# A change to a kernel

A Trainium2 kernel in raw Bass. Each change is traced through the code before it is run; then its result is given, and at the end why.

## The inputs

The reference program's inputs, by name, type and shape:

~~~text
x: float32 [8, 512, 256]
ctx_512: float32 [8, 1024, 128]
L0_attn_conv_w: float32 [256, 1, 3, 3]
L0_attn_pe_w: float32 [256, 256]
L0_attn_qkv_w: float32 [768, 256]
L0_attn_out_w: float32 [256, 256]
L0_xattn_Wk: float32 [256, 256]
L0_xattn_bk: float32 [256]
L0_xattn_Wq: float32 [256, 256]
L0_xattn_bq: float32 [256]
L0_xattn_Wv: float32 [256, 256]
L0_xattn_bv: float32 [256]
L0_xattn_Wck: float32 [128, 256]
L0_xattn_bck: float32 [256]
L0_xattn_Wcq: float32 [256, 256]
L0_xattn_bcq: float32 [256]
L0_xattn_Wcv: float32 [128, 256]
L0_xattn_bcv: float32 [256]
L0_xattn_Wp: float32 [256, 256]
L0_xattn_bp: float32 [256]
L0_ffn_signatures_raw: float32 [64, 256]
L0_ffn_knot_values: float32 [8]
L0_ffn_temperature: float32 [1]
L0_ffn_compress_w1: float32 [256, 64]
L0_ffn_compress_b1: float32 [64]
L0_ffn_compress_w2: float32 [64, 2]
L0_ffn_compress_b2: float32 [2]
L0_ffn_spline_w1: float32 [64, 2, 16]
L0_ffn_spline_b1: float32 [64, 16]
L0_ffn_spline_w2: float32 [64, 16, 1]
L0_ffn_spline_b2: float32 [64, 1]
L0_ffn_directions: float32 [64, 256]
L0_ffn_norm_gamma: float32 [256]
L0_ffn_norm_beta: float32 [256]
L0_ffn_output_scale: float32 [1]
~~~

## The kernel

This version passes the check below. Parts that the changes do not touch are left out, as marked.

~~~python
import concourse.bass as bass
from concourse import mybir
from collections import namedtuple
from contextlib import ExitStack
class Steps:
    def __init__(self, sem, per_batch, b):
        self.sem, self.per_batch, self.b, self.n = sem, per_batch, b, 0
    def mark(self, instruction):
        instruction.then_inc(self.sem, 1)
        self.n += 1
    def wait(self, engine):
        engine.wait_ge(self.sem, self.b * self.per_batch + self.n)
    def end(self):
        assert self.n == self.per_batch, (self.n, self.per_batch)
def decoder_layer(nc, x, xT, ctxT, conv_w, peT, qkT, vT, outT, Wk, bk, Wq, bq, Wv, bv, Wck, bck, Wcq, bcq,
# ... lines 16 to 21 left out
    AX = mybir.AxisListType
    B, S, D = x.shape
    CC, SC = ctxT.shape[1:]
    H, HD, P = 16, 16, 128
    KD = D // P
    NT = S // P
    NC = SC // P
    RH = S // H
    TILES = signatures.shape[0]
# ... lines 31 to 34 left out
    SCALE = 1.0 / HD ** 0.5
    GW, GH = 32, 4
    HG = H // GH
# ... lines 38 to 46 left out
    SELF, CROSS = 0, 1
# ... lines 48 to 50 left out
    ALL_SCORES = HG * STEPS * GH
    ALL_STEPS = HG * STEPS
    RING, EXP_RING = 4, 4
    BURST = 4
# ... lines 55 to 62 stand in the diff
    ACT_NORMS = [h < BY_DMA and h not in (9, 11, 13) for h in range(H)]
    DVE_TILES = [NT - a for a in ACT_NORMS]
    DVE_PER_BATCH, ACT_PER_BATCH = sum(DVE_TILES), sum(ACT_NORMS)
    PV1_BANKS = (4, 6)
    FFN_USES = 1
# ... lines 68 to 85 stand in the diff
            return ctx.enter_context(nc.sbuf_tensor(name, shape, dt))
        def sem(name):
            return ctx.enter_context(nc.semaphore(name))
# ... lines 89 to 101 stand in the diff
        sig_work = sb("sig_work", [TILES, 2, D])
        sigT = sb("sigT", [P, KD, ST])
# ... lines 104 to 110 left out
        ident, identb = sb("ident", [P, P]), sb("identb", [P, P], bf16)
# ... lines 112 to 120 left out
        featA = sb("featA", [P, KD, S])
        featB = sb("featB", [P, KD, S])
        x_res = sb("x_res", [P, NT, D])
        r_sb = sb("r_sb", [P, NT, D])
        y_sb = sb("y_sb", [P, NT, D])
        v_nat = sb("v_nat", [P, NT, D], bf16)
        qk_nat = sb("qk_nat", [P, NT, 2, CHUNKS, GW], bf16)
        o1T = sb("o1T", [P, KD, S], bf16)
        v1 = sb("v1", [P, H, 4, GW], bf16)
        q_1, k_1 = sb("q_1", [P, HG, S], bf16), sb("k_1", [P, HG, S], bf16)
        xs = sb("xs", [P, KD, S])
        q_s, k_s, q_c = sb("q_s", [P, HG, S]), sb("k_s", [P, HG, S]), sb("q_c", [P, HG, S])
        k_c = sb("k_c", [P, HG, SC])
        v_flat = sb("v_flat", [P, STEPS * H * (HD + 1) + GW - HD - 1])
        v_all = v_flat[:, 0:STEPS * H * (HD + 1)].rearrange("p (t h j) -> p t h j", t=STEPS, h=H)
# ... lines 136 to 141 stand in the diff
        top_half = sb("top_half", [P, 2, GH, NT, 2])
        rec = sb("rec", [P, 2, NT, GH])
        masked = sb("masked", [P, GH, S], bf16)
# ... lines 145 to 178 left out
        bank = ctx.enter_context(nc.psum_tensor("bank", [P, 8, 512], fp32))
        def bankb(i, n=1):
            return bank[:, i:i + n, :].rearrange("p a n -> p (a n)").bitcast(bf16)
        waited = {e: sem(f"waited_{n}") for n, e in (("pe", nc.tensor), ("dve", nc.vector), ("pool", nc.gpsimd), ("sp", nc.sync))}
        w_first, w_in, pad_ready = (sem(n) for n in ("w_first", "w_in", "pad_ready"))
        x_in, xn_in, ctx_in = sem("x_in"), sem("xn_in"), sem("ctx_in")
        const_ready, init_step = sem("const_ready"), sem("init_step")
        sig_tr, sig_ready = sem("sig_tr"), sem("sig_ready")
        dve_step, ffn_step = sem("dve_step"), sem("ffn_step")
        conv_step, conv_done = sem("conv_step"), sem("conv_done")
        v1_ready = sem("v1_ready")
        s1_mm, s1_evac, e1_ready = sem("s1_mm"), sem("s1_evac"), sem("e1_ready")
        qk_ready = sem("qk_ready")
# ... lines 192 to 198 stand in the diff
        ln_stats, ln_var_in, ln_rstd, ln_done = ([sem(f"{n}{k}") for k in range(4)] for n in ("ln_stats", "ln_var", "ln_rstd", "ln_done"))
        pj_mm, pj_evac = sem("pj_mm"), sem("pj_evac")
        ck_mm, ck_evac = sem("ck_mm"), sem("ck_evac")
        vj_mm, vj_evac = sem("vj_mm"), sem("vj_evac")
        slot_in, slot_out = sem("slot_in"), sem("slot_out")
        cross_top = sem("cross_top")
        sT_mm, pT_ready, causal_done = sem("sT_mm"), sem("pT_ready"), sem("causal_done")
        rec_step, y_done = sem("rec_step"), sem("y_done")
        route_mm, gelu_in, hidden_in, gelu_done = sem("route_mm"), sem("gelu_in"), sem("hidden_in"), sem("gelu_done")
        comp_mm, comp_b, comp_done, gate_exp, sel_ready = sem("comp_mm"), sem("comp_b"), sem("comp_done"), sem("gate_exp"), sem("sel_ready")
        expert_ready, tiles_in = sem("expert_ready"), sem("tiles_in")
        gather_in, param_read, spline_done = sem("gather_in"), sem("param_read"), sem("spline_done")
        out_dma = sem("out_dma")
        def own_wait(engine):
            engine.sem_inc(waited[engine], 1)
# ... lines 214 to 220 stand in the diff
                   (bp_row[:], bp.partition_broadcast(P)), (gamma_row[:], gamma.partition_broadcast(P)),
                   (beta_row[:], beta.partition_broadcast(P)), (sig_raw[0:TILES, :], signatures),
                   (knot_row[:], knots.partition_broadcast(P)), (temp[:, 0:1], temperature.partition_broadcast(P)),
                   (scale_col[:], output_scale.partition_broadcast(P)), (cw1_sb[:], wide(cw1)),
# ... lines 225 to 229 left out
        unit_of = [(kind, n) for n in range(HG // 2) for kind in range(2)] + [(2, n) for n in range(HG // 2)]
        def spare_row(i):
            return HD * (1 - i % 2)
        unit_dst, unit_w, unit_bias = (q_s, k_s, q_c), (wq_sb, wk_sb, wcq_sb), (bq_col, bk_col, bcq_col)
        PAIRS, CTX_PAIRS = (NT + NC) // 2, NC // 2
# ... lines 235 to 273 left out
        tail_uses = {("expert",): 0, "late": 1}
# ... lines 275 to 344 left out
        def _(pool):
# ... lines 346 to 389 left out
            def rstd(k, n):
                pool.wait_ge(ln_stats[k], (n + 1) * NT)
                own_wait(nc.gpsimd)
                nc.gpsimd.tensor_scalar(ln_var[:, k, :], mv[:, k, :, 1], EPS, None, ALU.add).then_inc(ln_var_in[k], 1)
                pool.wait_ge(ln_var_in[k], n + 1)
                nc.gpsimd.tensor_tensor(ln_r[:, k, :], ln_var[:, k, :], minus_half[:], ALU.pow).then_inc(ln_rstd[k], 1)
            def batch(b, prev=True, ahead=True):
                def causal(s):
                    u = s % NT
                    pool.wait_ge(pT_ready, b * ALL_SCORES + GH * (s + 1))
                    own_wait(nc.gpsimd)
                    diagonal = pT[:, s % PT_SLOTS, :, P * u:P * (u + 1)]
                    nc.gpsimd.affine_select(out=diagonal, in_=diagonal, compare_op=ALU.is_ge, fill=0.0, base=0,
# ... lines 403 to 414 stand in the diff
                    own_wait(nc.gpsimd)
# ... lines 416 to 430 left out
        def _(act):
# ... lines 432 to 450 left out
            def first_qk(b, i):
                e = QK_AT[i]
                act.wait_ge(ex_mm, b * EXTRAS + e + 1)
                nc.scalar.copy(qk_nat[:, i, :, :, 0:HD], bank[:, EXTRA_BANKS[e], :].rearrange("p (a c j) -> p a c j", a=2, j=HD)).then_inc(qk_cast, 1)
# ... lines 455 to 459 left out
            def batch(b, prev=True, ahead=True):
                uses, base, c = all_uses[prev], uses_before(b, prev), b - 1
                def exp1(h):
                    if h >= E1_SLOTS:
                        act.wait_ge(p1T_in[h % E1_SLOTS], transposed(b, h - E1_SLOTS))
                    for t in range(NT):
                        act.wait_ge(s1_evac, (b * H + h) * NT + t + 1)
                        with nc.allow_low_precision(reason="the sum is rounded to bf16 as in the reference"):
                            nc.scalar.activation(e1[:, h % E1_SLOTS, t, :], s1[:, h % 2, t, :], ACT.Exp, bias=neg1[:, h % 2, t:t + 1],
                                                 scale=-1.0, accum_out=den1[:, h % 2, t:t + 1]).then_inc(e1_ready, 1)
                def norm1(h):
                    if h >= BY_DMA:
                        return
                    act.wait_ge(rden_ready, b * H + h + 1)
                    for t in range(DVE_TILES[h], NT):
                        e = e1[:, h % E1_SLOTS, t, :]
                        nc.scalar.activation(e, e, ACT.Copy, scale=rden1[:, h % 2, t:t + 1]).then_inc(p1_act, 1)
                def transposed_half(h):
                    n = b * (H - BY_DMA) + h - BY_DMA
                    act.wait_ge(tile_tr, n * NT + NT)
# ... lines 480 to 504 stand in the diff
                    q0 = P * s % S if s < SELF_STEPS else 0
                    for g in range(GH):
                        n = GH * s + g
                        act.wait_ge(sT_mm, b * ALL_SCORES + n + 1)
                        nc.scalar.activation(pT[:, s % PT_SLOTS, g, q0:S], exp_bank(n)[:, 0:S - q0], ACT.Exp,
                                             scale=SCALE).then_inc(pT_ready, 1)
                for h in range(H):
                    exp1(h)
                    if h >= 1:
                        norm1(h - 1)
# ... lines 515 to 531 stand in the diff
                    transposed_half(h)
                out1(1)
                if ahead:
                    first_qk(b + 1, 2)
                if prev:
                    local_exps(c)
                if ahead:
# ... lines 539 to 551 stand in the diff
                y_features(0, featA, c)
                y_features(1, featB, c)
                gate_exps(c)
                hidden(c)
                gelu(c)
# ... lines 557 to 566 stand in the diff
            batch(0, prev=False)
# ... lines 568 to 573 left out
        def _(dve):
            dve.sem_inc(conv_done, FIRST)
            def convolve(b):
                dve.wait_ge(x_in, b * 16 * KD + 16 * KD)
                for k in range(KD):
                    nc.vector.tensor_scalar(xs[:, k, :], xT_pad[:, k, 0:S], conv_sb[:, k, 0:1], None, ALU.mult).then_inc(conv_step, 1)
                    dve.wait_ge(conv_step, (b * KD + k) * 2 + 1)
                    nc.vector.scalar_tensor_tensor(xs[:, k, :], xT_pad[:, k, 1:S + 1], conv_sb[:, k, 1:2],
                                                   xs[:, k, :], ALU.mult, ALU.add).then_inc(conv_step, 1)
                    dve.wait_ge(conv_step, (b * KD + k) * 2 + 2)
                    nc.vector.scalar_tensor_tensor(xs[:, k, :], xT_pad[:, k, 2:S + 2], conv_sb[:, k, 2:3],
                                                   xs[:, k, :], ALU.mult, ALU.add).then_inc(conv_done, 1)
            def add_position(b):
                dve.wait_ge(ex_mm, b * EXTRAS + KD)
                for k in range(KD):
# ... lines 589 to 595 stand in the diff
                u = b * H + h
                for t in range(NT):
                    dve.wait_ge(s1_mm, u * NT + t + 1)
                    if h >= 2:
                        dve.wait_ge(e1_ready, (u - 2) * NT + t + 1)
                    nc.vector.tensor_scalar(s1[:, h % 2, t, :], bank[:, (NT * h + t) % A1_BANKS, :], -SCALE, None, ALU.mult, ALU.min,
                                            accum_out=neg1[:, h % 2, t:t + 1]).then_inc(s1_evac, 1)
            def ln_sums(k, n, src, steps):
# ... lines 604 to 606 left out
                own_wait(nc.vector)
# ... lines 608 to 630 left out
            def router_scores(c):
                dve.wait_ge(gate_exp, c * 2 + 1)
                nc.vector.tensor_copy(tile_scores, bank[:, 7, 0:NT * ST].rearrange("p (t n) -> p t n", t=NT)[:, :, CL:ST]).then_inc(tiles_in, 1)
# ... lines 634 to 692 left out
            def compressed(c):
                dve.wait_ge(comp_mm, c + 1)
                nc.vector.tensor_tensor(comp, bank[:, GATHER_BANKS[0], COMP_AT:COMP_AT + 2 * NT].rearrange("p (t i) -> p t i", t=NT),
                                        cb2_row[:].unsqueeze(1).broadcast_to([P, NT, 2]), ALU.add).then_inc(comp_b, 1)
# ... lines 697 to 739 left out
            def batch(b, prev=True, ahead=2):
# ... lines 741 to 746 left out
                def sum1(h):
                    dve.wait_ge(e1_ready, (b * H + h + 1) * NT)
# ... lines 749 to 751 left out
                def norm1(h):
                    dve.wait_ge(rden_ready, b * H + h + 1)
                    for t in range(DVE_TILES[h]):
                        e = e1[:, h % E1_SLOTS, t, :]
                        nc.vector.tensor_scalar(e, e, rden1[:, h % 2, t:t + 1], None, ALU.mult).then_inc(p1_dve, 1)
# ... lines 757 to 767 stand in the diff
                    nc.vector.tensor_copy(p1T[:, h % E1_SLOTS, 0:2].rearrange("p t j n -> p (t j n)"), bankb(0)).then_inc(tile_dve, 1)
                for h in range(H):
                    sum1(h)
# ... lines 771 to 797 stand in the diff
                if ahead:
                    first_qk(b + 1, 0)
                dve.wait_ge(xn_in, b * 16 + 16)
# ... lines 801 to 807 stand in the diff
                if prev:
                    local_gates(c, sf, 0)
                ln_apply(0, b, normalized(0, x_res, x_res))
                if prev:
# ... lines 812 to 818 stand in the diff
                        use, g = uses["max", m, r], (r + 2) % GH
                        dve.wait_ge(slot_in, base + use + 1)
                        scores = slot(uses, use)
                        if kind == SELF:
                            n = P * (u + 1)
                            own_wait(nc.vector)
                            nc.vector.tensor_tensor_reduce(masked[:, g, 0:n], scores[:, 0:n], mask_w[:, S - n:S], -1.0, -MASKED, ALU.add, ALU.min,
                                                           top_s[:, i % 2, u, GW * g + spare_row(i):GW * g + spare_row(i) + 1]).then_inc(slot_out, 1)
# ... lines 827 to 846 left out
                def finish(kind, i):
# ... lines 848 to 851 left out
                    nc.vector.reciprocal(rec[:, kind], o[:, :, :, HD]).then_inc(rec_step, 1)
                    dve.wait_ge(rec_step, b * 2 * HG + n + 1)
                    nc.vector.tensor_tensor(y if kind == SELF else y_tmp[:], o[:, :, :, 0:HD],
                                            rec[:, kind].unsqueeze(3).broadcast_to([P, NT, GH, HD]), ALU.mult).then_inc(slot_out, 1)
                    if kind == CROSS:
                        dve.wait_ge(slot_out, base + use + 1)
                        nc.vector.tensor_tensor(y, y, y_tmp[:], ALU.add).then_inc(y_done, 1)
                for m in range(LEAD):
                    if m == NT + 2:
                        put_rows(SELF, 0)
                    maxima(m)
# ... lines 863 to 873 stand in the diff
                    if prev and s == LATE_STEP:
# ... lines 875 to 889 left out
                    if s == ALL_STEPS - NC:
                        do(nc.vector.tensor_tensor(x_res[:], x_res[:], over_tiles(bp_row), ALU.add))
                    for part in outputs_behind(s):
                        finish(*part)
# ... lines 894 to 899 stand in the diff
                st.end()
# ... lines 901 to 921 left out
            dve.wait_ge(w_first, W_FIRST)
# ... lines 923 to 929 stand in the diff
            setup = [0]
            def link(ins):
                ins.then_inc(sig_ready, 1)
                setup[0] += 1
                dve.wait_ge(sig_ready, setup[0])
# ... lines 935 to 946 left out
            link(nc.vector.tensor_scalar(sig_sum[:, 1], sig_sum[:, 0], 0.0, None, ALU.is_lt))
            link(nc.vector.tensor_scalar(sig_sum[:, 0], sig_sum[:, 0], 0.0, None, ALU.is_gt))
            link(nc.vector.tensor_tensor(sigT[:, :, 0:CL], sig_sum[:, 0], sig_sum[:, 1], ALU.subtract))
            link(nc.vector.tensor_tensor(knot_step[:], knot_row[:, 1:NK], knot_row[:, 0:NK - 1], ALU.subtract))
# ... lines 951 to 964 stand in the diff
            batch(B - 2, ahead=1)
            batch(B - 1, ahead=0)
            tail(B - 1)
        @block.tensor
        def _(pe):
            for primed in (vj_mm, ck_mm):
                pe.sem_inc(primed, FIRST)
            mm = nc.tensor.matmul
            def project(dst, lhsT, rhs, tiles=KD):
                for k in range(tiles):
                    last = mm(dst, lhsT(k), rhs(k), start=(k == 0), stop=(k == tiles - 1))
# ... lines 976 to 985 left out
            def position(b, m):
                pe.wait_ge(conv_done, FIRST + b * KD + KD)
                project(bank[:, EXTRA_BANKS[m], :], lambda k: pe_sb[:, k, P * m:P * (m + 1)],
                        lambda k: xs[:, k, :]).then_inc(ex_mm, 1)
            def first_qk(b, i):
                if i == 0:
                    pe.wait_ge(ex_evac, (b + 1) * KD)
                project(bank[:, EXTRA_BANKS[QK_AT[i]], :], lambda k: xs[:, k, P * i:P * (i + 1)], lambda k: qk_sb[:, k, :]).then_inc(ex_mm, 1)
# ... lines 994 to 1001 left out
            def token_out(w, first_bank, done):
                for t in range(NT):
                    last = project(bank[:, first_bank + t // 2, D * (t % 2):D * (t % 2 + 1)], lambda k: featA[:, k, P * t:P * (t + 1)],
                                   lambda k: w[:, k, :])
                    if t % 2:
                        last.then_inc(done, 1)
# ... lines 1008 to 1012 left out
            def heads_to_features(c):
                pe.wait_ge(y_done, (c + 1) * HG)
                to_features(y_sb, 5, y_tr)
            def second_out(c):
                pe.wait_ge(y_evac, c * 2 + 1)
                token_out(wp_sb, 5, wp_mm)
# ... lines 1019 to 1021 left out
            def route(c):
                pe.wait_ge(y_evac, c * 2 + 2)
# ... lines 1024 to 1029 stand in the diff
                pe.wait_ge(expert_ready, (c + 1) * NT)
                own_wait(nc.tensor)
                for t in range(NT):
                    last = nc.tensor.transpose(dst[0:TILES, P * t:P * (t + 1)], expert[:, t, :], ident[:])
                last.then_inc(slot_in, 1)
            def compressed(c):
                pe.wait_ge(gelu_done, c + 1)
                for t in range(NT):
                    last = mm(bank[:, GATHER_BANKS[0], COMP_AT + 2 * t:COMP_AT + 2 * t + 2], hT[:, P * t:P * (t + 1)], cw2_sb[:], start=True, stop=True)
                last.then_inc(comp_mm, 1)
# ... lines 1040 to 1053 stand in the diff
                    i, rows = h // GH, slice(GW * (h % GH), GW * (h % GH + 1))
                    for t in range(NT):
                        n = NT * h + t
                        pe.wait_ge(s1_evac, b * H * NT + n - A1_BANKS + 1)
                        mm(bank[:, n % A1_BANKS, :], q_1[rows, i, P * t:P * (t + 1)], k_1[rows, i, :], start=True, stop=True,
                           tile_position=(GW * (h % GH), 0)).then_inc(s1_mm, 1)
# ... lines 1060 to 1085 left out
                def keep_clock(at, n):
                    for _ in range(n):
                        mm(bank[:, at, :], identb[:], k_1[:, 0, :], start=True, stop=True)
# ... lines 1089 to 1092 left out
                def values(i):
                    if i == 0:
# ... lines 1095 to 1097 left out
                        if ahead:
# ... lines 1099 to 1110 stand in the diff
                        else:
                            t = 2 * (i - CTX_PAIRS) + half
                            last = project(dst, lambda k: featB[:, k, P * t:P * (t + 1)], lambda k: wv_sb[:, k, :])
                    last.then_inc(vj_mm, 1)
                def context_key(u):
                    n, half = u // 2, u % 2
                    if u > 0:
                        pe.wait_ge(ck_evac, b * 2 * CTX_UNITS + 2 * u)
                    elif prev:
# ... lines 1120 to 1168 stand in the diff
                        pe.wait_ge(param_read, b)
                    if prev and u == 5:
                        pe.wait_ge(spline_done, b)
                    for k in range(KD):
                        if u == 0:
                            pe.wait_ge(x_evac, b * KD + k + 1)
                        last = mm(bank[:, UNIT_BANKS[u], :], w[:, k, P * n:P * (n + 1)], featB[:, k, :], start=(k == 0), stop=(k == KD - 1))
                    last.then_inc(pj_mm, 1)
                pv1(H - 5)
                pv1(H - 4)
# ... lines 1179 to 1208 stand in the diff
                        n = P * (u + 1)
                        mm(dst[:, 0:n], q_s[rows, i, P * u:n], k_s[rows, i, 0:n], start=True, stop=True,
                           tile_position=(GW * g, 0)).then_inc(slot_in, 1)
                    else:
                        t, half = u // 2, u % 2
                        mm(dst, q_c[rows, i, P * t:P * (t + 1)], k_c[rows, i, S * half:S * (half + 1)], start=True, stop=True,
                           tile_position=(GW * g, 0)).then_inc(slot_in, 1)
                def max_rows(kind, i):
                    if kind == SELF:
                        pe.wait_ge(slot_out, base + uses["max", NT * i + NT - 1, GH - 1] + 1)
# ... lines 1219 to 1249 left out
                def pv(j, steps=range(BURST)):
# ... lines 1251 to 1255 left out
                    for s in range(first, last_step + 1):
                        kind, i, u = part_of(s)
                        q0, tile = (P * u, u) if kind == SELF else (0, NT + u)
                        for g in range(GH):
                            at = tile * H * (HD + 1) + (GH * i + g) * (HD + 1)
                            last = mm(dst[GW * g:GW * (g + 1), q0:S], v_flat[:, at:at + GW], pT[:, s % PT_SLOTS, g, q0:S],
                                      start=(s % BURST == 0), stop=(s % BURST == BURST - 1), tile_position=(0, GW * g))
                    if last_step % BURST == BURST - 1:
                        last.then_inc(slot_in, 1)
                FIRST_HALF, SECOND_HALF = range(BURST // 2), range(BURST // 2, BURST)
                def o_transpose(kind, i):
                    pe.wait_ge(slot_out, base + uses["pv", bursts_of(kind, i)[-1]] + 1)
                    dst = free_slot(b, base, uses, uses["o", kind, i])
                    for t in range(NT):
# ... lines 1270 to 1276 stand in the diff
                    for r in range(GH):
                        scores(m, r)
                    if m == 0:
# ... lines 1280 to 1296 stand in the diff
                        for r in range(n * g, n * (g + 1)):
                            scores(first + r // GH, r % GH)
# ... lines 1299 to 1310 left out
                    for part in outputs_behind(s):
                        o_transpose(*part)
                if ahead:
# ... lines 1314 to 1322 stand in the diff
                base = uses_before(c + 1, True)
                pe.wait_ge(slot_out, base)
                heads_to_features(c)
# ... lines 1326 to 1341 stand in the diff
            for k in range(KD):
                last = nc.tensor.transpose(bank[:, 0, TILES * k:TILES * (k + 1)], sig_work[:, 0, P * k:P * (k + 1)],
                                           ident[0:TILES, 0:TILES])
            last.then_inc(sig_tr, 1)
# ... lines 1346 to 1352 stand in the diff
            batch(B - 2)
            batch(B - 1, ahead=False)
# ... lines 1355 to 1375 left out
        bias = arrays[n].reshape(2, 2, 4, 16).transpose(2, 1, 3, 0)
# ... lines 1377 to 1382 left out
~~~

## The check

Each version is built for the chip and then run in the instruction-level simulator with its race detector on. The run must end, and the outputs must be finite and agree with the reference within bounds. A version can fail by a data race, a semaphore race, a deadlock, NaN or inf, wrong values, a read of memory that it has not written, or a refusal by the build. The simulator fills memory that was never written with NaN and refuses most reads of bytes that still belong to an earlier tile. The race detector takes semaphore waits and drains, with what follows from them, as order. Queue order serves between TensorE's matmuls and transposes, except in the row-tile case below; on another engine it does not order a compute instruction's write after an earlier compute instruction's read, whatever the distance. It also counts as data races, when nothing orders them, two engines on one PSUM bank and 32-partition quadrant, reads included; two matmuls from different row tiles of one tiling mode into one bank and quadrant; and two Pool instructions in which different Q7 cores both read or both write the same 16 partitions, the cores being counted from each operand's start partition. A wait on an engine's compute instruction covers its earlier compute instructions. Most reads of SBUF or PSUM bytes last written under another tensor's name are refused, padding included.

## Change 1, to the kernel above

~~~diff
--- before.py
+++ after.py
@@ -55,8 +55,10 @@
     BURSTS = STEPS // BURST
     CHUNKS = 16
     EXTRAS = KD + NT + 2
-    EXTRA_BANKS = (7, 6, 7, 6, 2, 5, 7, 3)
-    QK_AT, V_AT = (2, 3, 4, 7), 5
+    EXTRA_BANKS = (7, 4, 7, 0, 5, 7, 1, 6)
+    QK_ORDER, V_AT = (0, 2, 3, 1), 4
+    QK_AT, QK_TURN = (2, 7, 3, 6), [QK_ORDER.index(i) for i in range(NT)]
+    OUT_BANK, WEIGHT_PARTS = 2, 3
     A1_BANKS, E1_SLOTS = 4, 5
     FILLERS = 8
     BY_DMA = H - 2
@@ -68,18 +70,18 @@
     USES = ALL_SCORES + (4 + BURSTS) * HG + FFN_USES
     EXPERT_LEAD, GATHER_LEAD, SPLINE_LEAD = 1, 2, 3
     GATHER_BANKS, COMP_AT = (4, 5, 6), NT * PARAMS
-    VALUES_LEAD, VALUES_BANKS = (1, 5), (7, 6)
+    VALUES_LEAD, VALUES_BANK = (1, 6), 6
     HALVES_FROM = 9
     LATE_STEP = 37
     LATE_BANKS, LATE_EXP_BANKS = (6, 7), (4, 5, 0, 1, 2, 3)
     LATE_RING = len(LATE_BANKS)
     UNITS, CTX_UNITS = 3 * HG // 2, HG
-    UNIT_BANKS = (4, 5, 6, 7, 4, 5)
+    UNIT_BANKS = (4, 5, 7, 7, 4, 5)
     PT_SLOTS = 6
     FIRST = 1
     DVE_STEPS = 5
     FFN_STEPS = 70
-    SIG_STEPS = 24
+    SIG_STEPS = 29
     ctx = ExitStack()
     with ctx:
         def sb(name, shape, dt=fp32):
@@ -89,13 +91,13 @@
         conv_sb = sb("conv_sb", [P, KD, 3])
         pe_sb = sb("pe_sb", [P, KD, D])
         qk_sb, v_sb = sb("qk_sb", [P, KD, 2 * D]), sb("v_sb", [P, KD, D])
-        out_sb = sb("out_sb", [P, KD, D])
+        out_b = sb("out_b", [P, WEIGHT_PARTS, KD, D], bf16)
         wq_sb, wk_sb, wv_sb = sb("wq_sb", [P, KD, D]), sb("wk_sb", [P, KD, D]), sb("wv_sb", [P, KD, D])
         wcq_sb, wck_sb, wcv_sb = sb("wcq_sb", [P, KD, D]), sb("wck_sb", [P, D]), sb("wcv_sb", [P, D])
         wp_sb = sb("wp_sb", [P, KD, D])
         bq_col, bk_col = sb("bq_col", [P, HG]), sb("bk_col", [P, HG])
         bcq_col, bck_col = sb("bcq_col", [P, HG]), sb("bck_col", [P, HG])
-        one_col, live_col, live_part = sb("one_col", [P, 2]), sb("live_col", [P, 2]), sb("live_part", [P, 2, GH])
+        one_col, live_col = sb("one_col", [P, 2]), sb("live_col", [P, 2])
         bv_row, bcv_row, bp_row = sb("bv_row", [P, D]), sb("bcv_row", [P, D]), sb("bp_row", [P, D])
         gamma_row, beta_row = sb("gamma_row", [P, D]), sb("beta_row", [P, D])
         sig_raw = sb("sig_raw", [P, D])
@@ -136,6 +138,7 @@
         o_rows = featA
         work = sb("work", [P, PT_SLOTS * GH * S])
         y_tmp = sb("y_tmp", [P, NT, GH, HD])
+        live_part = y_tmp[:, 0, 0:2, 0:GH]
         neg1, den1 = sb("neg1", [P, 2, NT], bf16), sb("den1", [P, 2, NT], bf16)
         rden1 = sb("rden1", [P, 2, NT])
         top_s, top_c = sb("top_s", [P, 2, NT, P]), sb("top_c", [P, 2, NT, P])
@@ -192,7 +195,7 @@
         rden_ready, p1_dve, p1_act = (sem(n) for n in ("rden_ready", "p1_dve", "p1_act"))
         p1T_in = [sem(f"p1T_in{i}") for i in range(E1_SLOTS)]
         tile_tr, tile_dve, tile_act = sem("tile_tr"), sem("tile_dve"), sem("tile_act")
-        o1_mm, o1_copied, tok_ready = sem("o1_mm"), sem("o1_copied"), sem("tok_ready")
+        o1_mm, o1_copied = sem("o1_mm"), sem("o1_copied")
         ex_mm, ex_evac, qk_cast, v_cast = (sem(n) for n in ("ex_mm", "ex_evac", "qk_cast", "v_cast"))
         x_tr, x_evac, y_tr, y_evac = (sem(n) for n in ("x_tr", "x_evac", "y_tr", "y_evac"))
         out_mm, res_done, wp_mm = sem("out_mm"), sem("res_done"), sem("wp_mm")
@@ -214,7 +217,7 @@
         def wide(w):
             return w.rearrange("(k p) n -> p k n", p=P)
         first_weights = [(conv_sb[:], wide(conv_w)), (pe_sb[:], wide(peT)), (qk_sb[:], wide(qkT)), (v_sb[:], wide(vT))]
-        weights = [(wck_sb[:], Wck), (bck_col[:], bck), (out_sb[:], wide(outT)), (wq_sb[:], wide(Wq)), (wk_sb[:], wide(Wk)), (wv_sb[:], wide(Wv)),
+        weights = [(wck_sb[:], Wck), (bck_col[:], bck), (y_sb[:, 0:KD, :], wide(outT)), (wq_sb[:], wide(Wq)), (wk_sb[:], wide(Wk)), (wv_sb[:], wide(Wv)),
                    (wcq_sb[:], wide(Wcq)), (wcv_sb[:], Wcv), (wp_sb[:], wide(Wp)),
                    (bq_col[:], bq), (bk_col[:], bk), (bcq_col[:], bcq),
                    (bv_row[:], bv.partition_broadcast(P)), (bcv_row[:], bcv.partition_broadcast(P)),
@@ -403,12 +406,6 @@
                                             pattern=[[0, GH], [1, P]], channel_multiplier=-1).then_inc(causal_done, 1)
                 if prev:
                     rstd(1, b - 1)
-                    pool.wait_ge(wp_mm, b * 2)
-                    own_wait(nc.gpsimd)
-                pool.wait_ge(o1_copied, b * KD + 1)
-                own_wait(nc.gpsimd)
-                nc.gpsimd.tensor_copy(featA[:, 0, :].rearrange("p (r c) -> p r c", c=CHUNKS),
-                                      o1T[:, 0, :].rearrange("p (c r) -> p r c", c=CHUNKS)).then_inc(tok_ready, 1)
                 rstd(0, b)
                 if ahead:
                     pool.wait_ge(ln_rstd[0], b + 1)
@@ -480,25 +477,28 @@
                     nc.scalar.copy(p1T[:, h % E1_SLOTS, 2:4].rearrange("p t j n -> p (t j n)"), bankb(1)).then_inc(tile_act, 1)
                 def out1(k):
                     act.wait_ge(o1_mm, b * H + 8 * (k + 1))
-                    nc.scalar.copy(o1T[:, k, :], bank[:, PV1_BANKS[k], :]).then_inc(o1_copied, 1)
+                    nc.scalar.copy(o1T[:, k, :].rearrange("p (r c) -> p c r", c=CHUNKS),
+                                   bank[:, PV1_BANKS[k], :].rearrange("p (c r) -> p c r", c=CHUNKS)).then_inc(o1_copied, 1)
                 def features():
                     for k in range(KD):
                         act.wait_ge(x_tr, b * KD + k + 1)
-                        nc.scalar.copy(featB[:, k, :], bank[:, k, :]).then_inc(x_evac, 1)
+                        nc.scalar.copy(featB[:, k, :], bank[:, OUT_BANK + k, :]).then_inc(x_evac, 1)
                 def context_key(e):
                     u, i = e // 2, 2 * (e // 4) + e % 2
                     half = u % 2
                     act.wait_ge(ck_mm, FIRST + b * CTX_UNITS + u + 1)
                     nc.scalar.activation(k_c[:, i, S * half:S * (half + 1)], bank[:, 5, :], ACT.Identity,
                                          bias=bck_col[:, i:i + 1], scale=live_col[:, i % 2:i % 2 + 1]).then_inc(ck_evac, 1)
+                def unit(u, half):
+                    kind, n = unit_of[u]
+                    i = 2 * n + half
+                    act.wait_ge(pj_mm, b * UNITS + u + 1)
+                    nc.scalar.activation(unit_dst[kind][:, i, :], bank[:, UNIT_BANKS[u], :], ACT.Identity,
+                                         bias=unit_bias[kind][:, i:i + 1], scale=live_col[:, half:half + 1]).then_inc(pj_evac, 1)
                 def units(*which):
                     for u in which:
-                        kind, n = unit_of[u]
-                        act.wait_ge(pj_mm, b * UNITS + u + 1)
-                        for half in range(2):
-                            i = 2 * n + half
-                            nc.scalar.activation(unit_dst[kind][:, i, :], bank[:, UNIT_BANKS[u], :], ACT.Identity,
-                                                 bias=unit_bias[kind][:, i:i + 1], scale=live_col[:, half:half + 1]).then_inc(pj_evac, 1)
+                        unit(u, 0)
+                        unit(u, 1)
                 def probabilities(s):
                     if s >= PT_SLOTS:
                         act.wait_ge(slot_in, base + uses["pv", (s - PT_SLOTS) // BURST] + 1)
@@ -515,17 +515,17 @@
                     if h == 12:
                         out1(0)
                     if prev:
-                        if h == 0:
+                        if h == 1:
                             y_features(0, featA, c)
+                    if ahead and h == 4:
+                        first_qk(b + 1, 0)
+                    if prev:
                         if h == 4:
                             y_features(1, featB, c)
                         if h == 6:
                             gate_exps(c)
+                        if h == 7:
                             hidden(c)
-                    if ahead and h == 5:
-                        first_qk(b + 1, 0)
-                    if ahead and h == 7:
-                        first_qk(b + 1, 1)
                     if 0 <= h - 8 < 2 * CTX_UNITS:
                         context_key(h - 8)
                 for h in range(BY_DMA, H):
@@ -539,13 +539,18 @@
                     first_v(b + 1)
                     first_qk(b + 1, 3)
                 features()
-                units(0, 1, 2)
+                unit(0, 0)
+                unit(1, 0)
+                if ahead:
+                    first_qk(b + 1, 1)
+                unit(0, 1)
+                unit(1, 1)
+                units(2)
                 if prev:
                     gelu(c)
-                units(3)
                 if prev:
                     compress(c)
-                units(4, 5)
+                units(3, 4, 5)
                 for s in range(ALL_STEPS):
                     probabilities(s)
             def tail(c):
@@ -557,10 +562,11 @@
                 compress(c)
                 local_exps(c)
             act.wait_ge(pad_ready, 3)
-            for i in range(NT - 1):
-                first_qk(0, i)
+            first_qk(0, 0)
+            first_qk(0, 2)
             first_v(0)
-            first_qk(0, NT - 1)
+            first_qk(0, 3)
+            first_qk(0, 1)
             act.wait_ge(w_in, W_IN)
             act.wait_ge(const_ready, 1)
             act.wait_ge(sig_ready, SIG_STEPS)
@@ -589,7 +595,7 @@
                     nc.vector.tensor_tensor(xs[:, k, :], bank[:, EXTRA_BANKS[k], :], xs[:, k, :], ALU.add).then_inc(ex_evac, 1)
             def first_qk(b, *tiles):
                 for i in tiles:
-                    dve.wait_ge(qk_cast, b * NT + i + 1)
+                    dve.wait_ge(qk_cast, b * NT + QK_TURN[i] + 1)
                     for a, dst in enumerate((q_1, k_1)):
                         nc.vector.transpose(dst[:, i, :], qk_nat[:, i, a].rearrange("p c j -> p (c j)")).then_inc(qk_ready, 1)
             def scores1(b, h):
@@ -757,11 +763,10 @@
                 def values(i):
                     dve.wait_ge(vj_mm, FIRST + b * PAIRS + i + 1)
                     row, t = (bcv_row, NT + 2 * i) if i < CTX_PAIRS else (bv_row, 2 * (i - CTX_PAIRS))
-                    at = 7 if i < CTX_PAIRS else VALUES_BANKS[i - CTX_PAIRS]
+                    at = 7 if i < CTX_PAIRS else VALUES_BANK
                     nc.vector.tensor_tensor(v_all[:, t:t + 2, :, 0:HD], bank[:, at, :].rearrange("p (t h j) -> p t h j", t=2, h=H),
                                             row[:].rearrange("p (h j) -> p h j", h=H).unsqueeze(1).broadcast_to([P, 2, H, HD]),
                                             ALU.add).then_inc(vj_evac, 1)
-                scores1(b, 1)
                 def transposed_half(h):
                     n = b * (H - BY_DMA) + h - BY_DMA
                     dve.wait_ge(tile_tr, n * NT + 2)
@@ -771,27 +776,24 @@
                     norm1(h)
                     if prev and h == BY_DMA:
                         cluster_gates(c, sf, 0)
-                    if ahead and h == 3:
+                    if ahead and h == 2:
                         add_position(b + 1)
+                    if prev and h == 6:
+                        router_scores(c)
                     if h >= BY_DMA:
                         transposed_half(h)
                     if h + 2 < H:
                         scores1(b, h + 2)
                     if prev:
-                        if h == 0:
+                        if h == 1:
                             second_residual(c, sf)
-                        if h == 1:
+                        if h == 2:
                             dve.wait_ge(out_dma, FIRST + (b - 1) * 16)
                             second_norm(c)
-                        if h == 6:
-                            router_scores(c)
                     if h in (7, 9, 11, 13):
                         values((h - 7) // 2)
                 if prev:
                     cluster_gates(c, sf, 1)
-                dve.wait_ge(o1_copied, b * KD + KD)
-                nc.vector.tensor_copy(featA[:, 1, :].rearrange("p (r c) -> p r c", c=CHUNKS),
-                                      o1T[:, 1, :].rearrange("p (c r) -> p r c", c=CHUNKS)).then_inc(tok_ready, 1)
                 if prev:
                     cluster_pick(sf)
                     cluster_choice(c, sf)
@@ -801,7 +803,7 @@
                 for i in range(2):
                     dve.wait_ge(out_mm, b * 2 + i + 1)
                     nc.vector.tensor_tensor(x_res[:, 2 * i:2 * i + 2, :].rearrange("p a n -> p (a n)"),
-                                            x_res[:, 2 * i:2 * i + 2, :].rearrange("p a n -> p (a n)"), bank[:, i, :],
+                                            x_res[:, 2 * i:2 * i + 2, :].rearrange("p a n -> p (a n)"), bank[:, OUT_BANK + i, :],
                                             ALU.add).then_inc(res_done, 1)
                 dve.wait_ge(res_done, b * 2 + 2)
                 ln_sums(0, b, x_res, st)
@@ -812,7 +814,7 @@
                     local_gates(c, sf, 1)
                     expert_choice(c, sf)
                 if ahead:
-                    first_qk(b + 1, 1)
+                    first_qk(b + 1, 2)
                 def maxima(m):
                     kind, i, u = part_of(m)
                     for r in range(GH):
@@ -863,11 +865,11 @@
                     if prev and m == EXPERT_LEAD:
                         expert_columns(base, uses)
                     if ahead and m in (0, 1):
-                        first_qk(b + 1, 2 + m)
-                    if prev and m == SPLINE_LEAD:
-                        compressed(c)
+                        first_qk(b + 1, QK_ORDER[2 + m])
                     if m in VALUES_LEAD:
                         values(CTX_PAIRS + VALUES_LEAD.index(m))
+                    if prev and m == GATHER_LEAD:
+                        compressed(c)
                     if prev and m == SPLINE_LEAD:
                         spline(c, sf)
                 for s in range(ALL_STEPS):
@@ -894,6 +896,8 @@
                 if ahead:
                     scores1(b + 1, 0)
                 outputs(LAST_BURST)
+                if ahead:
+                    scores1(b + 1, 1)
                 finish(CROSS, HG - 1)
                 if prev:
                     sf.end()
@@ -923,7 +927,7 @@
             dve.wait_ge(pad_ready, 3)
             convolve(0)
             add_position(0)
-            first_qk(0, 0, 1, 2, 3)
+            first_qk(0, *QK_ORDER)
             dve.wait_ge(w_in, W_IN)
             dve.wait_ge(const_ready, 1)
             q0, q1 = sig_work[:, 0, :], sig_work[:, 1, :]
@@ -951,14 +955,20 @@
             for col in (bk_col, bck_col):
                 pairs = col[:].rearrange("p (n i) -> p n i", i=2)
                 link(nc.vector.tensor_tensor(pairs, pairs, one_col[:].unsqueeze(1).broadcast_to([P, HG // 2, 2]), ALU.add))
-            link(nc.vector.tensor_reduce(live_part[:], ident[:].rearrange("p (g i j) -> p i g j", i=2, j=HD), AX.X, ALU.add))
-            link(nc.vector.tensor_reduce(live_col[:], live_part[:], AX.X, ALU.add))
+            rest = y_sb[:, 0:KD, :]
+            for part in range(WEIGHT_PARTS):
+                link(nc.vector.tensor_copy(out_b[:, part], rest))
+                if part < WEIGHT_PARTS - 1:
+                    link(nc.vector.tensor_tensor(rest, rest, out_b[:, part], ALU.subtract))
+            link(nc.vector.tensor_reduce(live_part, ident[:].rearrange("p (g i j) -> p i g j", i=2, j=HD), AX.X, ALU.add))
+            link(nc.vector.tensor_reduce(live_col[:], live_part, AX.X, ALU.add))
             link(nc.vector.tensor_scalar(temp[:, 1:2], temp[:, 0:1], 1e-6, None, ALU.add))
             link(nc.vector.reciprocal(temp[:, 2:3], temp[:, 1:2]))
             link(nc.vector.tensor_scalar(temp[:, 2:3], temp[:, 2:3], -1.0, None, ALU.mult))
             assert setup[0] == SIG_STEPS and SIG_NAT == 5
             convolve(1)
             scores1(0, 0)
+            scores1(0, 1)
             batch(0, prev=False)
             for b in range(1, B - 2):
                 batch(b)
@@ -1024,6 +1034,7 @@
                 for t in range(NT):
                     last = project(bank[:, 7, ST * t:ST * (t + 1)], lambda k: featB[:, k, P * t:P * (t + 1)], lambda k: sigT[:, k, :])
                 last.then_inc(route_mm, 1)
+            def hidden_features(c):
                 project(bank[0:HID, 5, :], lambda k: cw1_sb[:, k, :], lambda k: featB[:, k, :]).then_inc(gelu_in, 1)
             def expert_columns(c, base, uses):
                 dst = free_slot(c + 1, base, uses, uses["expert",])
@@ -1040,14 +1051,20 @@
             def gather(c, base, uses):
                 params, *dirs = GATHER_BANKS
                 pe.wait_ge(slot_out, base + uses["expert",] + 1)
+                pe.wait_ge(comp_b, c + 1)
                 for t in range(NT):
                     mm(bank[:, params, PARAMS * t:PARAMS * (t + 1)], expertT[:, P * t:P * (t + 1)], table[:, D:TABLE], start=True, stop=True)
                 for t in range(NT):
                     last = mm(bank[:, dirs[t // 2], D * (t % 2):D * (t % 2 + 1)], expertT[:, P * t:P * (t + 1)], table[:, 0:D], start=True, stop=True)
                 last.then_inc(gather_in, 1)
-            def first_scores(b, t):
-                mm(bank[:, t, :], q_1[0:GW, 0, P * t:P * (t + 1)], k_1[0:GW, 0, :], start=True, stop=True,
-                   tile_position=(0, 0)).then_inc(s1_mm, 1)
+            def first_scores(b, h, t):
+                rows = slice(GW * h, GW * (h + 1))
+                mm(bank[:, t, :], q_1[rows, 0, P * t:P * (t + 1)], k_1[rows, 0, :], start=True, stop=True,
+                   tile_position=(GW * h, 0)).then_inc(s1_mm, 1)
+            def second_scores(b):
+                for t in range(NT):
+                    pe.wait_ge(s1_evac, b * H * NT + t + 1)
+                    first_scores(b, 1, t)
             def batch(b, prev=True, ahead=True):
                 uses, base, c = all_uses[prev], uses_before(b, prev), b - 1
                 def scores1(h):
@@ -1099,12 +1116,12 @@
                             pe.wait_ge(qk_cast, (b + 1) * NT + 1)
                     else:
                         pe.wait_ge(vj_evac, b * PAIRS + i)
-                    if i == CTX_PAIRS + 1:
-                        pe.wait_ge(pj_evac, b * 2 * UNITS + 6)
-                        if prev:
-                            pe.wait_ge(spline_done, b)
+                    if i == CTX_PAIRS and ahead:
+                        pe.wait_ge(qk_cast, (b + 2) * NT)
+                    if i == CTX_PAIRS + 1 and prev:
+                        pe.wait_ge(spline_done, b)
                     for half in range(2):
-                        dst = bank[:, 7 if i < CTX_PAIRS else VALUES_BANKS[i - CTX_PAIRS], D * half:D * (half + 1)]
+                        dst = bank[:, 7 if i < CTX_PAIRS else VALUES_BANK, D * half:D * (half + 1)]
                         if i < CTX_PAIRS:
                             t = 2 * i + half
                             last = mm(dst, ctx_sb[:, P * t:P * (t + 1)], wcv_sb[:], start=True, stop=True)
@@ -1120,49 +1137,58 @@
                         pe.wait_ge(hidden_in, b)
                     mm(bank[:, 5, :], wck_sb[:, P * n:P * (n + 1)], ctx_sb[:, S * half:S * (half + 1)],
                        start=True, stop=True).then_inc(ck_mm, 1)
-                scores1(1)
-                if prev:
-                    heads_to_features(c)
                 for h in range(2, H):
                     scores1(h)
+                    if prev and h == 2:
+                        heads_to_features(c)
+                        second_out(c)
                     if h >= 5:
                         pv1(h - 5)
+                    if ahead and h == 3:
+                        for m in range(KD):
+                            position(b + 1, m)
+                    if ahead and h == 4:
+                        first_qk(b + 1, 0)
+                        pe.wait_ge(ex_evac, (b + 2) * KD)
                     if prev:
-                        if h == 2:
-                            second_out(c)
-                        if ahead and h == 4:
-                            pe.wait_ge(ln_stats[1], b * NT)
                         if h == 5:
-                            if ahead:
-                                pe.wait_ge(ex_evac, (b + 2) * KD)
                             tokens_to_features(c)
                         if h == 6:
                             if ahead:
                                 pe.wait_ge(qk_cast, (b + 1) * NT + 1)
                             route(c)
-                    if ahead and h in (3, 4):
-                        position(b + 1, h - 3)
-                    if ahead and h == 5:
-                        first_qk(b + 1, 0)
-                    if ahead and h == 7:
-                        if prev:
-                            pe.wait_ge(y_evac, b * 2)
-                        first_qk(b + 1, 1)
+                        if h == 7:
+                            hidden_features(c)
                     if h in (8, 10, 12, 14):
                         values((h - 8) // 2)
                     if h in (9, 11, 13, 15):
                         context_key((h - 9) // 2)
-                    if ahead and h == 9:
-                        pe.wait_ge(qk_cast, (b + 1) * NT + 2)
                     if 9 <= h < 13:
                         keep_clock(6, 4 if h % 2 else 2)
+                def tokens(t, k):
+                    for part in range(WEIGHT_PARTS):
+                        last = mm(bank[:, OUT_BANK + t // 2, D * (t % 2):D * (t % 2 + 1)], o1T[:, k, P * t:P * (t + 1)], out_b[:, part, k, :],
+                                  start=(k == 0 and part == 0), stop=(k == KD - 1 and part == WEIGHT_PARTS - 1))
+                    return last
+                def token_out_begin():
+                    pe.wait_ge(o1_copied, b * KD + 1)
+                    for t in range(0, NT, 2):
+                        tokens(t, 0)
+                def token_out_end():
+                    pe.wait_ge(o1_copied, b * KD + 2)
+                    for t in range(NT):
+                        if t % 2:
+                            tokens(t, 0)
+                        last = tokens(t, 1)
+                        if t % 2:
+                            last.then_inc(out_mm, 1)
                 def unit(u):
                     kind, n = unit_of[u]
                     w = unit_w[kind]
                     if u == 1 and ahead:
                         pe.wait_ge(v_cast, (b + 2) * 2)
                     if u == 3:
-                        pe.wait_ge(vj_evac, b * PAIRS + CTX_PAIRS + 1)
+                        pe.wait_ge(pj_evac, b * 2 * UNITS + 6)
                     if u in (4, 5):
                         pe.wait_ge(pj_evac, b * 2 * UNITS + 2 * (u - 3))
                     if prev and u == 4:
@@ -1179,30 +1205,33 @@
                 transpose_tiles(H - 2)
                 pv1(H - 3)
                 transpose_tiles(H - 1)
+                token_out_begin()
                 pe.wait_ge(ck_evac, (b + 1) * 2 * CTX_UNITS)
                 pe.wait_ge(vj_evac, b * PAIRS + CTX_PAIRS)
                 pv1(H - 2)
                 pv1(H - 1)
                 if ahead:
                     first_qk(b + 1, 2)
-                pe.wait_ge(tok_ready, (b + 1) * KD)
-                token_out(out_sb, 0, out_mm)
+                token_out_end()
                 if ahead:
                     first_v(b + 1)
                     first_qk(b + 1, 3)
                 for i in range(NT):
                     pe.wait_ge(ln_done[0], b * NT + i + 1)
                     for k in range(KD):
-                        last = nc.tensor.transpose(bank[:, k, P * i:P * (i + 1)], x_res[:, i, P * k:P * (k + 1)], ident[:])
+                        last = nc.tensor.transpose(bank[:, OUT_BANK + k, P * i:P * (i + 1)], x_res[:, i, P * k:P * (k + 1)], ident[:])
                         if i == NT - 1:
                             last.then_inc(x_tr, 1)
                 pe.wait_ge(o1_copied, (b + 1) * KD)
                 unit(0)
                 unit(1)
+                if ahead:
+                    first_qk(b + 1, 1)
                 def scores(m, r):
                     kind, i, u = part_of(m)
                     if r == 0 and u == 0:
-                        pe.wait_ge(pj_evac, b * 2 * UNITS + (4 * (i // 2) + 2 + i % 2 + 1 if kind == SELF else 2 * HG + i + 1))
+                        made = (2, 4, 7, 8)[i] if kind == SELF else 2 * HG + i + 1
+                        pe.wait_ge(pj_evac, b * 2 * UNITS + made)
                     g = (r + 2) % GH
                     dst, rows = free_slot(b, base, uses, uses["max", m, r]), slice(GW * g, GW * (g + 1))
                     if kind == SELF:
@@ -1270,7 +1299,7 @@
                         last = nc.tensor.transpose(dst[:, P * t:P * (t + 1)], o_rows[:, kind, P * t:P * (t + 1)], ident[:])
                     last.then_inc(slot_in, 1)
                 if ahead:
-                    pe.wait_ge(qk_cast, (b + 2) * NT)
+                    pe.wait_ge(qk_cast, (b + 1) * NT + 3)
                 for m in range(LEAD):
                     if m == NT + 2:
                         max_rows(SELF, 0)
@@ -1280,17 +1309,16 @@
                         unit(2)
                     if prev and m == EXPERT_LEAD:
                         expert_columns(c, base, uses)
-                    if prev and m == GATHER_LEAD:
-                        pe.wait_ge(pj_evac, b * 2 * UNITS + 6)
-                        gather(c, base, uses)
-                    if prev and m == SPLINE_LEAD:
-                        compressed(c)
-                    if m in (3, 4):
-                        unit(m)
-                    if m == 5:
-                        unit(5)
                     if m in VALUES_LEAD:
                         values(CTX_PAIRS + VALUES_LEAD.index(m))
+                    if prev and m == GATHER_LEAD:
+                        pe.wait_ge(pj_evac, b * 2 * UNITS + 4)
+                        compressed(c)
+                    if prev and m == GATHER_LEAD + 1:
+                        pe.wait_ge(vj_evac, b * PAIRS + CTX_PAIRS + 1)
+                        gather(c, base, uses)
+                    if 3 <= m < 6:
+                        unit(m)
                 for s in range(ALL_STEPS):
                     first, n = maxima_before(s), maxima_before(s + 1) - maxima_before(s)
                     for g in range(GH):
@@ -1314,9 +1342,10 @@
                     pe.wait_ge(qk_ready, (b + 2) * NT * 2)
                     for t in range(NT):
                         pe.wait_ge(pT_ready, b * ALL_SCORES + last_exp(t) + 1)
-                        first_scores(b + 1, t)
+                        first_scores(b + 1, 0, t)
                 pv(LAST_BURST, SECOND_HALF)
-                keep_clock(5, FILLERS // 2)
+                if ahead:
+                    second_scores(b + 1)
                 o_transpose(CROSS, HG - 1)
                 keep_clock(5, FILLERS // 2)
             def tail(c):
@@ -1326,16 +1355,18 @@
                 second_out(c)
                 tokens_to_features(c)
                 route(c)
+                hidden_features(c)
                 compressed(c)
                 expert_columns(c, base, tail_uses)
                 gather(c, base, tail_uses)
             pe.wait_ge(w_first, W_FIRST)
             for m in range(KD):
                 position(0, m)
-            for i in range(NT - 1):
-                first_qk(0, i)
+            first_qk(0, 0)
+            first_qk(0, 2)
             first_v(0)
-            first_qk(0, NT - 1)
+            first_qk(0, 3)
+            first_qk(0, 1)
             pe.wait_ge(const_ready, 1)
             pe.wait_ge(w_in, W_IN)
             pe.wait_ge(sig_ready, 5)
@@ -1346,7 +1377,8 @@
             pe.wait_ge(sig_ready, SIG_STEPS)
             pe.wait_ge(qk_ready, NT * 2)
             for t in range(NT):
-                first_scores(0, t)
+                first_scores(0, 0, t)
+            second_scores(0)
             batch(0, prev=False)
             for b in range(1, B - 2):
                 batch(b)
~~~

### Trace

1. Hunks in order.
- Constants: EXTRA_BANKS (7,4,7,0,5,7,1,6), QK_ORDER (0,2,3,1), QK_AT (2,7,3,6), OUT_BANK 2, three weight parts, one values bank (6) at leads 1 and 6, UNIT_BANKS[2] = 7, SIG_STEPS 29.
- Buffers: `out_sb` becomes bf16 `out_b`; `live_part` is a view of `y_tmp`; `outT` loads into `y_sb`; `tok_ready` goes.
- Pool: the featA copy and its waits go.
- Act: `out1` permutes, features use banks 2 and 3, unit halves interleave, router work and `compress` move.
- DVE: `scores1(…,1)` moves to the previous batch's end; position, residual, router, values and compressed move; setup splits the weight.
- PE: second scores move, `hidden_features` splits off, token output is in two parts, bank waits change.

2. Extra counts. With KD=2, NT=4, PE issues position 0 and 1, qk0, qk2, two v, qk3, qk1: e = 0,1,2,3,4,5,6,7. QK_AT gives 2,3,6,7 for 0,2,3,1, and V_AT = 4 takes 4 and 5. Act casts in the order 0,2,3,1, and `QK_TURN` is [0,3,1,2], so DVE waits 1,2,3,4 in turn. DVE takes 0, then 2, then `QK_ORDER[2 + m]` = 3 and 1. The counts agree.

3. Is bank 4 free for position 1, and released before pv1(0)? Positions come at h=3, pv1 at h=5, and `pe.wait_ge(ex_evac, (b + 2) * KD)` stands at h=4. The old wait on `ln_stats[1]` guarded bank 6, which position no longer uses. The previous batch's exponentials in bank 4 have been read before the final pv can read pT.

4. Does `add_position` at DVE h=2 close a cycle? It needs PE's h=3 positions. Those follow scores1(3), whose last wait is the evacuation of head 2, done at DVE h=0. PE's h=2 `second_out` needs Act's y_features(0) at h=1, after exp1(0), exp1(1) and norm1(0); DVE's h=0 work supplies the denominators. Then scores1(4) follows ex_mm. No cycle. y_features(1) at Act h=4 needs tokens at PE h=5: scores1(5) needs head 4 evacuated (DVE h=2), and the norm follows that same evacuation. DVE h=6 `router_scores` waits for Act's h=6 gate_exps, which needs PE's h=6 route; that needs only head 5 scores evacuated. It advances.

5. Second scores: do banks 0 to 3 collide? `second_scores` waits `s1_evac, b*H*NT+t+1` with the new batch number, so bank t has been read by DVE before a row-tile-32 matmul writes it; that wait also orders it after the row-tile-0 matmul. DVE runs scores1(b+1,0), outputs(LAST_BURST), then scores1(b+1,1). PE runs first scores, the last pv, second scores, then the transpose that `finish` wants. Both queues advance. Even if `s1` shares storage with pT (allocation left out), outputs(LAST_BURST) waits for the last pv first. For B-1 neither side emits it, and the prologue emits both.

6. Permutation: `out1` writes o1T as (r c) from a bank read as (c r), c=16, r=32: the same map as the removed copies. featA loses its token role; its y_features writer waits y_tr, and DVE's second_residual waits wp_mm before later o_rows writes, so the removed Pool wait leaves no gap there.

7. Token accumulation: would `start` clear an open group? The PSUM page of the Trainium skill says first_mm clears bits across the whole 2 KiB bank. Begin does t=0 (bank 2) and t=2 (bank 3), k=0, parts 0,1,2. End finishes t=0 with k=1, then starts t=1 in bank 2 after t=0 is complete; t=2, then t=3 likewise. The deferral `if t % 2: tokens(t, 0)` keeps at most one open group per bank. Banks 2 and 3 last held head 15 scores; transpose_tiles(15) needs DVE norm1(15), later than scores1(15) on DVE, so begin is ordered behind those reads. The exact wait is in left-out lines, but the transpose must wait for its input.

8. Weight split: w_in precedes the first copy; 3 copies plus 2 subtractions, each linked, give 24+5=29. Three bf16 parts carry about fp32's mantissa, and both matmul operands are bf16. `rest` is [128,2,256], as is each part. `live_part` is [128,2,4], matching the reduce output. Each of these is written before its read and ordered by link. Growth is 3072-2048 = 1 KiB per partition, less 32 B; the total cannot be formed.

9. Unit counts: Act now makes q0, k0, q1, k1, then q2, q3, k2, k3, then q_c. `made` (2,4,7,8) and 9..12 match. Unit(4) waits only pj_evac 2, which no longer means bank 4 is free: q1, count 3, also reads it. Unit(3) precedes it on PE with wait 6, so that opening is shut; unit(5) as well. Unit(3) itself reuses bank 7 after count 6. Unit(2) in bank 7 follows v_cast, waited at unit(1).

10. Bank 0 and 1 for qk2 and qk3: pv1(15) needs the transposed tiles copied out, so both are free. Before the lead scores, `qk_cast (b+1)*NT+3` covers qk2 and qk3. qk1 in bank 6 follows o1_copied; values(4) then waits for (b+2)*NT. DVE's banks 2 and 3 reads precede the feature transposes by ln_done. In the prologue, the signature transposes use bank 0 after sig_ready 5, which DVE reaches only after all four casts.

11. Lead phase: m=0 unit2; m=1 values(4), bank 6; m=2 wait pj_evac 4 and compressed into bank 4; m=3 wait vj_evac +5, comp_b, gather into 4,5,6; m=4 unit4 after param_read, m=5 unit5 after spline_done; m=6 values(5) after spline_done. DVE does values(4) at m=1, compressed at m=2, spline at m=3. Act blocks in `compress` before unit 3, but scores through m=3 need only count 2, and m=4 only 4. Unit(3) needs 6, already made. No deadlock.

12. Left-out lines: `first_v` on PE has to protect bank 7 from qk0, as with the former banks; its threshold is unseen. The first exponential in bank 6 has to follow values(5), now at m=6 instead of m=5; that wait is unseen too. Neither is guessed at as a fault.

13. Hidden features: bank 5 is written at h=7 after route's y_evac wait; the context key at h=9 waits hidden_in. keep_clock on bank 6 at h=9 also follows that evacuation, and qk1 is no longer there. The tail has both calls.

14. Weighing: no printed line yields a fault. The riskiest new access is the second score matmul on banks 0 to 3, closed by `pe.wait_ge(s1_evac, b * H * NT + t + 1)`; next is the split token group, closed by the odd-t deferral. Residual risk lies in the unseen waits of step 12. The forecast is a pass.

Verdict before the run: it passes the check (chance of passing: 75 in 100).

### Result

The version passed the check. It also gave the right result on a Trainium2 chip.

## Why change 1 passed

A near version failed with a data race:

~~~text
PsumBankConflict: PSUM bank conflict (core 0): DVE READ(bank) and the earlier PE WRITE(bank) both use PSUM bank 4, partitions 0-31, and nothing orders them: the earlier instruction is PE instruction #1226 and engine DVE is only synchronized with PE instructions through #1222.
Prior Instruction I-17705 :  PE Matmult out=[dt.float32@bank_set+2243:[[4096, 128], [1, 65]]] in=[dt.float32@table_set+256:[[321, 64], [1, 65]], dt.float32@work_set+10624:[[12288, 64], [1, 128]]] start_tensor_calc=True stop_tensor_calc=True tile_size=(64, 128) tile_position=(0, 0) 
[cut]
~~~

From that version to this one:

~~~diff
--- before.py
+++ after.py
@@ -1049,11 +1049,10 @@
                     last = mm(bank[:, GATHER_BANKS[0], COMP_AT + 2 * t:COMP_AT + 2 * t + 2], hT[:, P * t:P * (t + 1)], cw2_sb[:], start=True, stop=True)
                 last.then_inc(comp_mm, 1)
-            def gather_params(base, uses):
-                params = GATHER_BANKS[0]
+            def gather(c, base, uses):
+                params, *dirs = GATHER_BANKS
                 pe.wait_ge(slot_out, base + uses["expert",] + 1)
+                pe.wait_ge(comp_b, c + 1)
                 for t in range(NT):
                     mm(bank[:, params, PARAMS * t:PARAMS * (t + 1)], expertT[:, P * t:P * (t + 1)], table[:, D:TABLE], start=True, stop=True)
-            def gather_directions():
-                dirs = GATHER_BANKS[1:]
                 for t in range(NT):
                     last = mm(bank[:, dirs[t // 2], D * (t % 2):D * (t % 2 + 1)], expertT[:, P * t:P * (t + 1)], table[:, 0:D], start=True, stop=True)
@@ -1316,8 +1315,7 @@
                         pe.wait_ge(pj_evac, b * 2 * UNITS + 4)
                         compressed(c)
-                        gather_params(base, uses)
                     if prev and m == GATHER_LEAD + 1:
                         pe.wait_ge(vj_evac, b * PAIRS + CTX_PAIRS + 1)
-                        gather_directions()
+                        gather(c, base, uses)
                     if 3 <= m < 6:
                         unit(m)
@@ -1361,6 +1359,5 @@
                 compressed(c)
                 expert_columns(c, base, tail_uses)
-                gather_params(base, tail_uses)
-                gather_directions()
+                gather(c, base, tail_uses)
             pe.wait_ge(w_first, W_FIRST)
             for m in range(KD):
~~~

The riskiest place is PSUM bank 4, shared by `compressed` and `gather`. PE's `compressed(c)` writes columns from `COMP_AT` of `GATHER_BANKS[0]` = 4 and increments `comp_mm`. DVE waits `comp_mm, c + 1`, reads the bank, and then increments `comp_b`.

In the old order gather came at m=2 and `compressed` at m=3. The parameter matmuls therefore preceded the awaited `comp_mm`, which covered them. This change puts `compressed` first. The parameter matmuls now come after the increment that DVE waited for, so only `pe.wait_ge(comp_b, c + 1)` orders them behind DVE's read.

The near version lacked that wait and called `gather_params(base, uses)` straight after `compressed(c)`. Its message names bank 4 and PE #1226, a matmul 65 columns wide reading `table`, with DVE synchronized only through #1222. Likely #1222 is the last `compressed` matmul, #1226 the fourth parameter matmul, and the DVE read the one in `compressed(c)`; that access is not named further.

The columns are disjoint, but the rule, from the check and the PSUM page, goes by bank and 32-partition quadrant. The page reports a TensorE write overlapping a VectorE read on trn2 as `PSUM_COLLISION`, with reads mostly wrong. The near version on a chip: not run.

The trace in hindsight. The forecast was right, and step 11 holds the deciding wait, "comp_b, gather into 4,5,6". It never says that `comp_b` protects DVE's bank 4 read, and step 14 ranks the second score matmul and the split token group as the riskiest places instead.

Step 4 is false in one clause: route "needs only head 5 scores evacuated". It also waits `y_evac, c * 2 + 2` and, with `ahead`, `qk_cast, (b + 1) * NT + 1`. Both are supplied earlier, so no cycle results.

Steps 6, 7, 10 and 12 rested partly on left-out lines: `second_residual`, the tile transposes, `pv1`, and the waits for banks 6 and 7. The simulator pass leaves none of these as a race in the checked run; the chip run shows only a right result.

To carry over. When a change reverses two producers that share a PSUM bank, recheck whether the reader's old wait still covers both. If the second producer now follows the awaited increment, look for its wait on the reader's completion, even where the columns are disjoint.
